# A change to a kernel

A Trainium2 kernel in raw Bass. Each change is traced through the code before it is run; then its result is given, and at the end why.

## The inputs

From the reference program:

~~~python
kernel_name = 'mk_cond_resid_d4_seqx_r2_c4d35f'
~~~

The reference program's inputs, by name, type and shape:

~~~text
x: float32 [16, 512, 512]
cond_1024: float32 [16, 512]
L0_cond_W1: float32 [512, 512]
L0_cond_b1: float32 [512]
L0_cond_W2: float32 [512, 512]
L0_cond_b2: float32 [512]
L1_cond_Wx: float32 [512, 512]
L1_cond_Wh: float32 [512, 512]
L1_cond_b: float32 [512]
L2_cond_W_f: float32 [512, 512]
L2_cond_b_f: float32 [512]
L2_cond_W_i: float32 [512, 512]
L2_cond_b_i: float32 [512]
L2_cond_W_h: float32 [512, 512]
L2_cond_b_h: float32 [512]
L3_cond_base_layer: float32 [512, 512]
L3_cond_w1: float32 [512, 512]
L3_cond_b1: float32 [512]
L3_cond_w2: float32 [512, 8192]
L3_cond_b2: float32 [8192]
L3_cond_ln_g: float32 [512]
L3_cond_ln_b: float32 [512]
~~~

## The kernel

This version passes the check below. Parts that the changes do not touch are left out, as marked.

~~~python
from contextlib import ExitStack
import concourse.bass as bass
from concourse import mybir
P = 128
B, T, D = 16, 512, 512
C = D // P
TS = 32
NBLK = T // TS
TOK = B * TS
RANK = 8
PADB = 32
EPS2 = 1e-8
# ... lines 13 to 16 left out
F32, F32R, F16, I32 = mybir.dt.float32, mybir.dt.float32r, mybir.dt.float16, mybir.dt.int32
ALU, ACT, AX = mybir.AluOpType, mybir.ActivationFunctionType, mybir.AxisListType
HEAD = 4
QUOTA = 6
# ... lines 21 to 23 left out
LAST_GROUPS = [("f", 0), ("i", 0), ("c", 0), ("f", 1), ("i", 1), ("c", 1), ("f", 2), ("i", 2), ("f", 3), ("i", 3), ("c", 2), ("c", 3)]
# ... lines 25 to 49 left out
def build(nc, x, cond, W1, b1, W2, b2, Wx, Wh, bx, Wf, bf, Wi, bi, Wc, bc, base, w1, c1, w2, c2, ln_g, ln_b, out):
    with ExitStack() as keep:
        def sb(name, shape, dt=F32):
            return keep.enter_context(nc.sbuf_tensor(name, shape, dt))
        ident = sb("ident", [P, P])
        condT = sb("condT", [P, C, PADB])
        x2_d, g_d, n_d = (nc.dram_tensor(s, [B, P, C, T], F32, kind="Internal").ap() for s in ("x2_d", "g_d", "n_d"))
        xa_d = nc.dram_tensor("xa_d", [RANK, B, D], F32, kind="Internal").ap()
        xb_d = nc.dram_tensor("xb_d", [B, 2 * RANK, D], F32, kind="Internal").ap()
        xnat = sb("xnat", [P, C, D])
        xnew = sb("xnew", [P, C, TOK])
        xt0 = sb("xt0", [P, C, TOK])
# ... lines 62 to 70 stand in the diff
    return steps[:].rearrange("p t c b -> p (t c b)").rearrange("p (c d) -> p c d", c=C)
def recurrence(nc, v):
# ... lines 73 to 78 stand in the diff
        def ps(name, shape):
            return ctx.enter_context(nc.psum_tensor(name, shape, F32))
        def sem(name):
# ... lines 82 to 94 stand in the diff
        with ExitStack() as early:
            stage = [early.enter_context(nc.sbuf_tensor(f"stage{e}", [P, C, D], F32)) for e in range(2)]
# ... lines 97 to 103 stand in the diff
        bank = [ps(f"bank{i}", [P, TOK]) for i in range(4)]
        trb = [ps(f"trb{i}", [P, TOK]) for i in range(2)]
        recb, aux = ps("recb", [P, TOK]), ps("aux", [P, TOK])
        rec = recb[:, 0:C * 2 * B].rearrange("p (c a b) -> p c a b", c=C, a=2)
        turned = recb[:, 2 * P:3 * P]
        lrp = [aux, bank[0], aux, bank[1]]
# ... lines 110 to 114 left out
        raw = {"1": by_chunk(hbuf), "2": by_chunk(xw[1]), "f": stage[0][:], "i": stage[1][:],
               "c": gates[:, 0:C]}
        wT1, wT2, wx, wh, w1h = xt[1][:], gn[:], xt[0][:], gates[:, 0:C], by_chunk(xw[1])
        ring = [flat(stage[0][:]), flat(stage[1][:]), flat(gates[:, 0:C])]
        c2s = gn
        lr = [rbuf[:, e, :].rearrange("p (r d) -> p r d", r=RANK) for e in range(2)]
        crow, cent, ae = sb("crow", [B, D]), sb("cent", [B, D]), sb("ae", [B, D])
        lng, lnb = sb("lng", [B, D]), sb("lnb", [B, D])
        row = sb("row", [1, 3, D])
# ... lines 124 to 127 left out
        hT, hgT = sb("hT", [P, C, PADB]), sb("hgT", [P, C, PADB])
        (d_cond, d_w1, d_w2, d_wx, d_wh, d_f, d_i, d_c, d_rows, d_ln, d_h1, d_bias, d_c2) = (
            sem("p_" + s) for s in "d_cond d_w1 d_w2 d_wx d_wh d_f d_i d_c d_rows d_ln d_h1 d_bias d_c2".split())
        d_ring, d_lr = [sem(f"p_d_ring{e}") for e in range(3)], [sem(f"p_d_lr{e}") for e in range(2)]
        (s_id, s_one, s_pad, s_cols, s_colsT, s_wt, s_w1T, s_w1Tv, s_w2T, s_w2Tv, s_z, s_zc, s_v, s_sg, s_turn, s_turned, s_ln, s_ae,
         s_mx, s_amx, s_wh, s_wxh, s_wxl, s_wt3, s_w3h, s_w3l, s_hyp, s_lr) = (
# ... lines 134 to 139 stand in the diff
        (s_tr, s_x1, s_x1h, s_x1l, s_mv, s_xp, s_xw, s_rec, s_pre0, s_pre, s_h, s_hs, s_x2, s_x2h, s_x2l, s_f, s_i, s_c, s_fs, s_is,
         s_gs, s_r, s_fr, s_in, s_g, s_n, s_h0) = (
            sem("r_" + s) for s in ("s_tr s_x1 s_x1h s_x1l s_mv s_xp s_xw s_rec s_pre0 s_pre s_h s_hs s_x2 s_x2h s_x2l s_f s_i s_c s_fs s_is "
                                    "s_gs s_r s_fr s_in s_g s_n s_h0").split())
        UP = C
        def cnt(j, per, pos):
            i, q = j
            return i * (2 * per) + (q * per + pos)
# ... lines 148 to 151 left out
        FIRST, LAST = (0, 0), (NBLK // 2 - 1, 1)
        def first(j, n=0):
# ... lines 154 to 156 left out
        def _(sp):
            def load_x(t0):
                for a in range(C):
                    sp.dma_start(xnat[:, a, :], x[a * P // TS:(a + 1) * P // TS, bass.ds(t0, TS), :]).then_inc(d_x, 16)
            def spill(dst, src, b, m, done):
                sp.dma_start(dst[:, :, m, bass.ds(b[0] * (2 * TS) + b[1] * TS, TS)].rearrange("b p t -> p b t"),
                             src.rearrange("p (b t) -> p b t", t=TS)).then_inc(done, 16)
# ... lines 164 to 167 left out
            def spill_gn(b, m):
                sp.wait_ge(s_g, cnt(b, C, UP + m + 1))
# ... lines 170 to 182 left out
            def weight(dst, src, done):
                sp.dma_start(dst, src.rearrange("(c p) d -> p c d", p=P)).then_inc(done, 16)
# ... lines 185 to 193 left out
            def factors_out(g):
                sp.wait_ge(s_lr, g + 1)
                for e in range(C):
                    src, d0 = lr[g % 2][e * PADB:e * PADB + B], (g % 2 * C + e) * (D // RANK)
# ... lines 198 to 219 left out
            sp.wait_ge(s_wh, 8)
# ... lines 221 to 224 left out
            for g in range(C):
                for e in range(C):
                    q = g * C + e
                    sp.dma_start(c2s[e * PADB:(e + 1) * PADB, g, :],
                                 as_row(v["c2"][q * D:(q + 1) * D]).to_broadcast([PADB, D])).then_inc(d_c2, 16)
# ... lines 230 to 236 left out
            load_x(3 * TS)
            factors_out(C - 1)
            spill_x2(FIRST)
            with sp.Fori(0, NBLK // 2 - 2) as i:
                for j, ahead in (((i, 1), 4), ((i + 1, 0), 5)):
                    middle(j, i * (2 * TS) + ahead * TS)
                    head(nxt(j))
            i = NBLK // 2 - 2
            middle((i, 1), 0)
            head((i + 1, 0))
            middle((i + 1, 0), None)
            head(LAST)
# ... lines 249 to 263 stand in the diff
                sp.wait_ge(s_n, cnt(LAST, C, UP + m + 1))
                spill(n_d, n_last[:, m, :], LAST, m, d_last)
            sp.wait_ge(d_x, 16 * C * (NBLK + 1))
            for e in range(2):
                sp.wait_ge(d_lr[e], 16 * C * 3)
            sp.wait_ge(d_bias, 64)
        @block.tensor
        def _(pe):
            def transpose(p, m, a):
                if m == 0 and a == 0:
                    pe.wait_ge(d_x, cnt(p, 16 * C, 16 * C))
                if a == 0 and (m >= 2 or not first(p)):
                    pe.wait_ge(s_x1, cnt(p, C, m - 1))
                done = nc.tensor.transpose(trb[m % 2][:, a * P:(a + 1) * P], xnat[:, a, m * P:(m + 1) * P], ident[:])
                if a == C - 1:
                    done.then_inc(s_tr, 1)
            def step(j, t):
                pe.wait_ge(s_hs, cnt(j, TS, t + 1))
# ... lines 282 to 289 left out
            def left_by_pass(n, b):
                kind, m = GROUPS[3 * C + n]
                pe.wait_ge({"f": s_fs, "i": s_is, "c": s_n}[kind], cnt(b, C, m + 1))
# ... lines 293 to 350 left out
            def first_block():
                at = 0
# ... lines 353 to 372 left out
            def steps(j, lo, hi, l2=True, prep=True):
                b = prv(j) if not first(j) else None
                for t in range(lo, hi):
# ... lines 376 to 378 left out
                    at, end = t * QUOTA, (t + 1) * QUOTA
# ... lines 380 to 485 left out
        def _(act):
# ... lines 487 to 514 left out
            def gate(b, kind, m, n=None):
                n = GROUPS.index((kind, m)) if n is None else n
                made, done, buf = (s_f, s_fs, fbuf) if kind == "f" else (s_i, s_is, ibuf)
# ... lines 518 to 520 left out
            def forget_share(b, m):
                act.wait_ge(s_fr, cnt(b, C, UP + m + 1))
                if first(b, NBLK - 1):
                    dst = g_last[:, m, :]
                else:
                    act.wait_ge(d_g[m % 2], cnt(b, 16 * C // 2, 16 * (m // 2) + 16))
                    dst = gst[:, m % 2, :]
# ... lines 528 to 577 left out
            for c in range(C):
                nc.scalar.copy(split["x"][0][:, c, :], wx[:, c, :]).then_inc(s_wxh, 1)
# ... lines 580 to 591 left out
            act.wait_ge(s_wh, 8)
            act.reg_load(unscale, whs[0:1, 3:4].bitcast(I32))
# ... lines 594 to 598 left out
            with act.Fori(0, NBLK // 2 - 1) as i:
                sigmoid_table()
                for j in ((i, 1), (i + 1, 0)):
                    steps(j, HEAD, TS)
                    steps(nxt(j), 0, HEAD)
            sigmoid_table()
            steps(LAST, HEAD, TS, prep=False)
# ... lines 606 to 625 stand in the diff
                pool.wait_ge(s_x1h, cnt(p, C, m + 1))
                nc.gpsimd.tensor_tensor(x1lo[:, m, :], xnew[:, m, :], x1hi[:, m, :].bitcast(F32), ALU.subtract).then_inc(s_x1l, 1)
            def x2_low(b, m):
                pool.wait_ge(s_x2h, cnt(b, C, m + 1))
                nc.gpsimd.tensor_tensor(x2lo[:, m, :], xt[b[1]][:, m, :], x2hi[:, m, :].bitcast(F32), ALU.subtract).then_inc(s_x2l, 1)
            def add_h(j, s):
                pool.wait_ge(s_h, cnt(j, 2 * TS, 2 * STAGE * (s + 1)))
                if s == 0:
                    pool.wait_ge(s_mv, cnt(j, C, C))
                xs = xt[j[1]][:].rearrange("p c (b t) -> p c b t", t=TS)[:, :, :, s * STAGE:(s + 1) * STAGE]
                nc.gpsimd.tensor_tensor(xs, xs, hbuf[:, s * STAGE:(s + 1) * STAGE].rearrange("p t c b -> p c b t"), ALU.add).then_inc(s_x2, 1)
            def shares(b, m):
                pool.wait_ge(s_r, cnt(b, C * PIECES, PIECES * (m + 1)))
                nc.gpsimd.tensor_tensor(ibuf[:, m % 2, :], ibuf[:, m % 2, :], rbuf[:, m % 2, :], ALU.mult).then_inc(s_in, 1)
                forget_part(b, m)
# ... lines 641 to 648 stand in the diff
                    shares(prv(b), C - 1)
                for m in range(C):
                    x2_low(b, m)
            def middle(j, l2=True, prep=True):
                p = nxt(nxt(j))
                b = prv(j) if not first(j) else None
# ... lines 655 to 658 left out
                if l2:
                    shares(b, 0)
                if prep:
                    x1_low(p, 1)
                if l2:
                    shares(b, 1)
# ... lines 665 to 672 left out
            nc.gpsimd.memset(ident[:], 0.0).then_inc(s_id, 1)
# ... lines 674 to 677 left out
            for c in range(C):
                pool.wait_ge(s_wxh, c + 1)
                nc.gpsimd.tensor_tensor(split["x"][1][:, c, :], wx[:, c, :], split["x"][0][:, c, :].bitcast(F32), ALU.subtract).then_inc(s_wxl, 1)
# ... lines 681 to 683 left out
            nc.gpsimd.partition_all_reduce(whs[:, 1:2], whs[:, 0:1], P, bass.bass_isa.ReduceOp.max).then_inc(s_amx, 1)
# ... lines 685 to 687 left out
            head((0, 1), l2=False)
            with pool.Fori(0, NBLK // 2 - 1) as i:
                for j in ((i, 1), (i + 1, 0)):
                    middle(j)
                    head(nxt(j))
            middle(LAST, prep=False)
# ... lines 694 to 704 stand in the diff
                dve.wait_ge(s_tr, cnt(p, C, m + 1))
                if not first(p):
                    dve.wait_ge(s_mv, cnt(prv(p), C, m + 1))
                    dve.wait_ge(s_x1l, cnt(prv(p), C, C if first(p, 1) else m + 1))
                nc.vector.tensor_tensor(xnew[:, m, :].rearrange("p (b t) -> p b t", t=TS), trb[m % 2][:].rearrange("p (b t) -> p b t", t=TS),
                                        gate2[:, m, :].unsqueeze(2).to_broadcast([P, B, TS]), ALU.mult).then_inc(s_x1, 1)
            def gate_sum(b, m):
                dve.wait_ge(s_fs, cnt(b, C, UP + m + 1))
                dve.wait_ge(s_is, cnt(b, C, UP + m + 1))
                dve.wait_ge(s_in, cnt(b, C, UP + m - 1))
                dve.wait_ge(s_fr, cnt(b, C, UP + m - 1))
                nc.vector.scalar_tensor_tensor(rbuf[:, m % 2, :], fbuf[:, m % 2, :], EPS2, ibuf[:, m % 2, :], ALU.add, ALU.add).then_inc(s_gs, 1)
# ... lines 717 to 721 left out
            def new_info(b, m, n=None):
                n = GROUPS.index(("c", m)) if n is None else n
                dve.wait_ge(s_c, cnt(b, C, UP + m + 1))
                dve.wait_ge(s_in, cnt(b, C, UP + m + 1))
                if first(b, NBLK - 1):
                    dst = n_last[:, m, :]
                else:
                    dve.wait_ge(d_n[m % 2], cnt(b, 16 * C // 2, 16 * (m // 2) + 16))
                    dst = nst[:, m % 2, :]
                nc.vector.scalar_tensor_tensor(dst, bank[n % 4][:], bias["c"][:, m:m + 1], ibuf[:, m % 2, :],
                                               ALU.add, ALU.mult).then_inc(s_n, 1)
# ... lines 733 to 749 left out
            def factors(g):
# ... lines 751 to 754 left out
                nc.vector.tensor_tensor(lr[g % 2], lrp[g][:].rearrange("p (d r) -> p r d", r=RANK),
                                        c2s[:, g, :].rearrange("p (d r) -> p r d", r=RANK), ALU.add).then_inc(s_lr, 1)
# ... lines 757 to 771 left out
            def steps(j, lo, hi, l2=True, prep=True, early=DVE_EARLY, late=DVE_LATE, work=work):
                for t in range(lo, hi):
                    if t == 0:
                        dve.wait_ge(s_xw, cnt(j, C, C))
                    dve.wait_ge(s_rec, cnt(j, TS, t + 1))
                    nc.vector.tensor_tensor(pre0[:], rec[:, :, 0, :], xw[j[1]][:, t], ALU.add).then_inc(s_pre0, 1)
                    dve.wait_ge(s_pre0, cnt(j, TS, t + 1))
                    nc.vector.tensor_tensor(pre[:], rec[:, :, 1, :], pre0[:], ALU.add).then_inc(s_pre, 1)
                    for item in early.get(t, []):
                        work(j, t, item, l2, prep)
                    dve.wait_ge(s_h, cnt(j, 2 * TS, 2 * t + 2))
# ... lines 783 to 788 stand in the diff
            for n, s in enumerate((s_c, s_fs, s_is, s_fr, s_in, s_g, s_n)):
                nc.vector.memset(pre0[:, 0, n:n + 1], 0.0).then_inc(s, UP)
            for n, s in enumerate(d_g + d_n):
                nc.vector.memset(pre0[:, 1, n:n + 1], 0.0).then_inc(s, 16)
            dve.wait_ge(d_cond, 16)
            nc.vector.tensor_reduce(stat[:, 0:1], crow[:], axis=AX.X, op=ALU.add).then_inc(s_ln, 1)
            dve.wait_ge(s_ln, 1)
            nc.vector.scalar_tensor_tensor(cent[:], stat[:, 0:1].to_broadcast([B, D]), -1.0 / D, crow[:], ALU.mult, ALU.add).then_inc(s_ln, 1)
            dve.wait_ge(s_cols, 1)
            dve.wait_ge(s_pad, 2)
            nc.vector.tensor_copy(condT[:, :, 0:B], cols).then_inc(s_colsT, 1)
            dve.wait_ge(s_ln, 3)
            nc.vector.tensor_scalar(stat[:, 2:3], stat[:, 1:2], 1.0 / D, LN_EPS, ALU.mult, ALU.add).then_inc(s_ln, 1)
# ... lines 802 to 807 left out
            nc.vector.tensor_tensor(hg[:], z, sg[:], ALU.mult).then_inc(s_v, 1)
# ... lines 809 to 815 left out
            nc.vector.scalar_tensor_tensor(cent[:], cent[:], stat[:, 0:1], lng[:], ALU.mult, ALU.mult).then_inc(s_ln, 1)
            dve.wait_ge(s_ln, 7)
            nc.vector.tensor_tensor(ae[:], cent[:], lnb[:], ALU.add).then_inc(s_ae, 1)
            dve.wait_ge(s_turn, 2)
            by_batch = turned.rearrange("p (c b) -> p c b", c=C)[:, :, 0:B]
            nc.vector.tensor_scalar(gate2[:], by_batch, 2.0, None, ALU.add).then_inc(s_turned, 1)
# ... lines 822 to 827 left out
            nc.vector.tensor_reduce(whs[:, 0:1], wh, axis=AX.XY, op=ALU.max, apply_absolute_value=True).then_inc(s_mx, 1)
            for m in range(2, C):
                dve.wait_ge(s_x1h, m + 1)
                nc.vector.tensor_tensor(x1lo[:, m, :], xnew[:, m, :], x1hi[:, m, :].bitcast(F32), ALU.subtract).then_inc(s_x1l, 1)
            dve.wait_ge(s_amx, 1)
            nc.vector.tensor_scalar(whs[:, 2:3].bitcast(I32), whs[:, 1:2].bitcast(I32), 0x7F800000, None, ALU.bitwise_and).then_inc(s_wh, 1)
            dve.wait_ge(s_wh, 1)
            nc.vector.tensor_scalar(whs[:, 0:1], whs[:, 2:3], 2.0 ** -100, 2.0 ** 120, ALU.max, ALU.min).then_inc(s_wh, 1)
            dve.wait_ge(s_wh, 2)
            nc.vector.tensor_scalar(whs[:, 3:4], whs[:, 0:1], 2.0 ** -14, None, ALU.mult).then_inc(s_wh, 1)
            nc.vector.tensor_scalar(whs[:, 1:2].bitcast(I32), whs[:, 0:1].bitcast(I32), -1, 254 << 23, ALU.mult, ALU.add).then_inc(s_wh, 1)
# ... lines 839 to 847 stand in the diff
            nc.vector.tensor_scalar(sbx[:], sbx[:], whs[:, 2:3], None, ALU.mult).then_inc(s_wh, 1)
            dve.wait_ge(s_turn, 3)
            nc.vector.tensor_scalar(h0wh[:], by_batch, whs[:, 2:3], None, ALU.mult).then_inc(s_turned, 1)
            dve.wait_ge(s_xw, C)
            dve.wait_ge(s_turned, 3)
            nc.vector.tensor_tensor(xw[0][:, 0], xw[0][:, 0], h0wh[:], ALU.add).then_inc(s_h0, 1)
            dve.wait_ge(s_h0, 1)
            steps(FIRST, 0, TS, early=DVE_FIRST_EARLY, late=DVE_FIRST_LATE, work=lambda j, t, item, l2, prep: first_work(item))
            steps((0, 1), 0, HEAD, early={}, late=DVE_SECOND_LATE, work=lambda j, t, item, l2, prep: first_work(item))
            with dve.Fori(0, NBLK // 2 - 1) as i:
                for j in ((i, 1), (i + 1, 0)):
                    steps(j, HEAD, TS)
                    steps(nxt(j), 0, HEAD)
            steps(LAST, HEAD, TS, prep=False)
            for m in range(C // 2, C):
                dve.wait_ge(s_x2h, cnt(LAST, C, m + 1))
                nc.vector.tensor_tensor(x2lo[:, m, :], xt[1][:, m, :], x2hi[:, m, :].bitcast(F32), ALU.subtract).then_inc(s_lowd, 1)
# ... lines 865 to 894 stand in the diff
            return ctx.enter_context(nc.sbuf_tensor(name, shape, dt))
        def ps(name, shape):
            return ctx.enter_context(nc.psum_tensor(name, shape, F32))
        def sem(name):
            return ctx.enter_context(nc.semaphore(name))
        NT = T // P
        PAIR = 2 * RANK
# ... lines 902 to 911 stand in the diff
        xa = sb("xa", [P, C, B, PAIR], F32R)
        xag = [sb(f"xag{q}", [P, C, 3 * GRP], F32R) for q in range(2)]
        xbr = [sb(f"xbr{q}", [YR, D]) for q in range(2)]
# ... lines 915 to 921 stand in the diff
        d_xa = sem("t_d_xa")
        d_g, d_n, d_x, d_xb = ([sem(f"t_d_{s}{q}") for q in range(2)] for s in ("g", "n", "x", "xb"))
        d_out = [sem(f"t_d_out{t}") for t in range(NT)]
        (s_zero, s_xat, s_xah, s_xal, s_xag, s_P, s_S, s_u, s_xp, s_H, s_x3, s_x3h, s_lowd, s_lowp, s_xbh, s_xbl,
         s_yp, s_yh, s_yl, s_op, s_o) = (
            sem("t_" + s) for s in ("s_zero s_xat s_xah s_xal s_xag s_P s_S s_u s_xp s_H s_x3 s_x3h s_lowd s_lowp s_xbh s_xbl "
                                    "s_yp s_yh s_yl s_op s_o").split())
        def cnt(b, per, pos):
            i, q = b
            return i * (2 * per) + (q * per + pos)
        def nxt(b):
            return (b[0], 1) if b[1] == 0 else (b[0] + 1, 0)
        def number(b):
            return b[0] * 2 + b[1]
# ... lines 936 to 939 left out
        def _(sp):
            streams = ((gin, g_d, d_g), (nin, n_d, d_n), (xin, x2_d, d_x))
            def load(q, b):
                for dst, src, done in streams:
                    sp.dma_start(dst[q], src[bass.ds(b, 1)].rearrange("a p c t -> (a p) c t")).then_inc(done[q], 16)
            def load_factor(q, b):
                for g in range(3):
                    sp.dma_start(grp(xbr[q], g), xb_d[bass.ds(b, 1), :, :].rearrange("a r d -> (a r) d")).then_inc(d_xb[q], 16)
            def load_ahead(b):
                sp.wait_ge(s_P, cnt(b, C, C))
                sp.wait_ge(s_S, cnt(b, C, C))
                sp.wait_ge(s_u, cnt(b, C, C))
                sp.wait_ge(s_xp, cnt(b, C, C))
# ... lines 953 to 955 left out
            def store(b):
                for t in range(NT):
                    sp.wait_ge(s_o, cnt(b, NT, NT + t + 1))
                    sp.dma_start(out[bass.ds(number(b), 1), t * P:(t + 1) * P, :].rearrange("a p d -> (a p) d"), oout[:, t, :]).then_inc(d_out[t], 16)
            sp.dma_start(xar[:], xa_d.rearrange("r b d -> (r b) d")).then_inc(d_xa, 16)
            sp.wait_ge(d_x2, 16 * C * NBLK)
            sp.dma_start(xin[1], x2_d[1]).then_inc(d_x[1], 16)
# ... lines 963 to 965 left out
            sp.wait_ge(d_last, 16 * 2 * C)
# ... lines 967 to 972 left out
            for q in range(2):
                store((B // 2 - 2, q))
            for q in range(2):
                store((B // 2 - 1, q))
            for t in range(NT):
# ... lines 978 to 997 stand in the diff
                nc.vector.tensor_tensor(X[b[1]][:, m, :], X[b[1]][:, m, :], U[b[1]][:, m, :], ALU.add).then_inc(s_x3, 1)
            def x3_low(b, m):
                dve.wait_ge(s_x3h, cnt(b, C, m + 1))
                nc.vector.tensor_tensor(x3lo[b[1]][:, m, :], X[b[1]][:, m, :], x3hi[b[1]][:, m, :].bitcast(F32), ALU.subtract).then_inc(s_lowd, 1)
            def factor_low(b):
                dve.wait_ge(s_xbh, cnt(b, 1, 1))
                nc.vector.tensor_tensor(grp(xbs[b[1]], 1), grp(xbr[b[1]], 1), grp(xbs[b[1]], 1).bitcast(F32), ALU.subtract).then_inc(s_xbl, 1)
            def y_low(b):
                dve.wait_ge(s_yh, cnt(b, 1, 1))
                nc.vector.tensor_tensor(grp(ys[b[1]], 2), grp(yp[b[1]], 2), grp(ys[b[1]], 2).bitcast(F32), ALU.subtract).then_inc(s_yl, 1)
            def body(b, ahead=True, behind=None):
                for m in range(C):
                    if ahead:
                        scans(nxt(b), m)
                    sum_u(b, m)
                    if m == 1 and behind:
                        y_low(behind)
                    if m == C - 1:
                        factor_low(b)
# ... lines 1017 to 1036 stand in the diff
                body((i, 1), True, (i, 0))
                body((i + 1, 0), True, (i, 1))
            body((B // 2 - 1, 1), False, (B // 2 - 1, 0))
            y_low((B // 2 - 1, 1))
        @block.gpsimd
        def _(pool):
            def times_n(b, m):
                q = b[1]
                if m == 0:
                    pool.wait_ge(d_n[q], b[0] * 16 + 16)
                pool.wait_ge(s_S, cnt(b, C, m + 1))
                nc.gpsimd.tensor_tensor(U[q][:, m, :], nin[q][:, m, :], Sb[:, m % 2, :], ALU.mult).then_inc(s_u, 1)
            def add_P(b, m):
                q = b[1]
                if m == 0:
                    pool.wait_ge(d_x[q], b[0] * 16 + 16)
                pool.wait_ge(s_P, cnt(b, C, m + 1))
                nc.gpsimd.tensor_tensor(X[q][:, m, :], xin[q][:, m, :], Pb[:, m % 2, :], ALU.add).then_inc(s_xp, 1)
            def x3_low(b, m):
                pool.wait_ge(s_x3h, cnt(b, C, m + 1))
                nc.gpsimd.tensor_tensor(x3lo[b[1]][:, m, :], X[b[1]][:, m, :], x3hi[b[1]][:, m, :].bitcast(F32), ALU.subtract).then_inc(s_lowp, 1)
            def body(b, ahead=True, before=None):
                if before:
                    pool.wait_ge(s_x3, cnt(before, C, C))
                    pool.wait_ge(s_lowd, cnt(before, LOW_BY_DVE, LOW_BY_DVE))
                for m in range(C):
                    if ahead:
                        times_n(nxt(b), m)
                        add_P(nxt(b), m)
                    if m >= LOW_BY_DVE:
# ... lines 1067 to 1074 stand in the diff
            for m in range(C):
                times_n((0, 1), m)
                add_P((0, 1), m)
            with pool.Fori(0, B // 2 - 1) as i:
                body((i, 1), True, (i, 0))
                body((i + 1, 0), True, (i, 1))
            body((B // 2 - 1, 1), False)
        @block.scalar
        def _(act):
            def free(b):
                act.wait_ge(s_op, cnt(b, NT, NT))
            def x3_high(b, m):
                act.wait_ge(s_x3, cnt(b, C, m + 1))
                nc.scalar.copy(x3hi[b[1]][:, m, :], X[b[1]][:, m, :]).then_inc(s_x3h, 1)
            def factor_high(b):
                act.wait_ge(d_xb[b[1]], b[0] * 48 + 48)
                nc.scalar.copy(xbs[b[1]][:], xbr[b[1]][:]).then_inc(s_xbh, 1)
            def factor_groups(b):
                nc.scalar.copy(xag[b[1]][:].rearrange("p c (g r) -> p c g r", r=GRP)[:, :, :, 0:PAIR],
                               xa[:, :, bass.ds(number(b), 1), :].to_broadcast([P, C, 3, PAIR])).then_inc(s_xag, 1)
            def y_high(b):
                act.wait_ge(s_yp, cnt(b, 1, 1))
                nc.scalar.copy(ys[b[1]][:], yp[b[1]][0:YR, :]).then_inc(s_yh, 1)
            def put_out(b, t):
                act.wait_ge(s_op, cnt(b, NT, 2 * NT + t + 1))
                act.wait_ge(d_out[t], number(b) * 16 + 16)
                nc.scalar.copy(oout[:, t, :], outp[t][:]).then_inc(s_o, 1)
            def body(b, behind=None):
                free(b)
                factor_groups(b)
                factor_high(b)
                for m in range(C):
                    x3_high(b, m)
                    if m == 0 and behind:
                        y_high(behind)
                    for t in ({2: (0,), 3: (1, 2, 3)}.get(m, ()) if behind else ()):
                        put_out(behind, t)
            act.wait_ge(s_xat, 1)
            nc.scalar.copy(xa[:, :, :, 0:RANK], xat[:].rearrange("p c r b -> p c b r")).then_inc(s_xah, 1)
            act.wait_ge(s_yl, 2)
            act.wait_ge(s_xal, 1)
            body((0, 0))
            with act.Fori(0, B // 2 - 1) as i:
                body((i, 1), (i, 0))
                body((i + 1, 0), (i, 1))
            body((B // 2 - 1, 1), (B // 2 - 1, 0))
            y_high((B // 2 - 1, 1))
            for t in range(NT):
                put_out((B // 2 - 1, 1), t)
        @block.tensor
        def _(pe):
            def product(b, t):
                q = b[1]
                pe.wait_ge(s_o, cnt(b, NT, t + 1))
                tok = slice(t * P, (t + 1) * P)
                for m in range(C):
                    for e, (a, w) in enumerate(((x3hi[q], bhi), (x3lo[q], bhi), (x3hi[q], blo))):
                        nc.tensor.matmul(outp[t][:], a[:, m, tok], w[:, m, :], start=(m == 0 and e == 0), stop=False)
            def low_rank(b, t):
                q = b[1]
                nc.tensor.matmul(outp[t][:], ys[q][:, t * P:(t + 1) * P], xbs[q][:], start=False, stop=True).then_inc(s_op, 1)
# ... lines 1136 to 1139 left out
            with pe.Fori(0, B // 2) as i:
                for q in range(2):
# ... lines 1142 to 1144 left out
                    pe.wait_ge(s_lowd, cnt(b, LOW_BY_DVE, LOW_BY_DVE))
                    pe.wait_ge(s_lowp, cnt(b, C - LOW_BY_DVE, C - LOW_BY_DVE))
# ... lines 1147 to 1179 left out
~~~

## The check

Each version is built for the chip and then run in the instruction-level simulator with its race detector on. The run must end, and the outputs must be finite and agree with the reference within bounds. A version can fail by a data race, a semaphore race, a deadlock, NaN or inf, wrong values, a read of memory that it has not written, or a refusal by the build. The simulator fills memory that was never written with NaN and refuses most reads of bytes that still belong to an earlier tile.

## Change 1, to the kernel above

~~~diff
--- before.py
+++ after.py
@@ -62,9 +62,13 @@
         xw = [sb(f"xw{q}", [P, TS, C, B]) for q in range(2)]
         hbuf = sb("hbuf", [P, TS, C, B])
         wx_hi, wx_lo = sb("wx_hi", [P, C, D], F32R), sb("wx_lo", [P, C, D], F32R)
+        U0, X0 = sb("U0", [P, C, T]), sb("X0", [P, C, T])
+        Sb, Pb = sb("Sb", [P, 2, T]), sb("Pb", [P, 2, T])
+        const = sb("const", [P, 2])
         gin, nin, xin, braw = [xnew[:], by_chunk(xw[0])], [by_chunk(hbuf), by_chunk(xw[1])], [xt0[:], xnat[:]], xnat[:]
         bhi, blo = wx_hi, wx_lo
         d_x2, d_last = (keep.enter_context(nc.semaphore(s)) for s in ("d_x2", "d_last"))
+        one, zero = (const[:, e:e + 1].to_broadcast([P, T]) for e in range(2))
         recurrence(nc, locals())
         tail(nc, locals())
 def by_chunk(steps):
@@ -73,6 +77,7 @@
     x, ident, condT = v["x"], v["ident"], v["condT"]
     x2_d, g_d, n_d, xa_d, xb_d = (v[k] for k in "x2_d g_d n_d xa_d xb_d".split())
     xnat, xnew, xw, hbuf, gin, nin, xin, braw, bhi, blo = (v[k] for k in "xnat xnew xw hbuf gin nin xin braw bhi blo".split())
+    U0, X0, Sb, Pb, const, one, zero = (v[k] for k in "U0 X0 Sb Pb const one zero".split())
     with ExitStack() as ctx:
         def sb(name, shape, dt=F32):
             return ctx.enter_context(nc.sbuf_tensor(name, shape, dt))
@@ -82,13 +87,13 @@
             return ctx.enter_context(nc.semaphore(name))
         split = {k: (sb(f"{k}_hi", [P, C, D], F32R), sb(f"{k}_lo", [P, C, D], F32R)) for k in "fic"}
         split["x"] = v["wx_hi"], v["wx_lo"]
-        wh_hi, wh_lo = sb("wh_hi", [P, C, D], F16), sb("wh_lo", [P, C, D], F16)
+        wh_hi, wh_lo = (b[:].bitcast(F16).rearrange("p e (f d) -> p (e f) d", d=D) for b in (Sb, Pb))
         whs = sb("whs", [P, 4])
         sbx = sb("sbx", [P, C])
         bias = {k: sb(f"bias_{k}", [P, C]) for k in "fic"}
         h0wh = sb("h0wh", [P, C, B])
         gate2 = sb("gate2", [P, C, B])
-        xt = [v["xt0"], sb("xt1", [P, C, TOK])]
+        xt = [v["xt0"], U0]
         with ExitStack() as late:
             g_last, n_last = (late.enter_context(nc.sbuf_tensor(s, [P, C, TOK], F32)) for s in ("g_last", "n_last"))
         x1hi, x1lo = sb("x1hi", [P, C, TOK], F32R), sb("x1lo", [P, C, TOK], F32R)
@@ -97,7 +102,7 @@
         x2hi, x2lo = sb("x2hi", [P, C, TOK], F32R), sb("x2lo", [P, C, TOK], F32R)
         hs = sb("hs", [P, C, 2, B], F16)
         pre0, pre = sb("pre0", [P, C, B]), sb("pre", [P, C, B])
-        gates, gn = sb("gates", [P, 6, TOK]), sb("gn", [P, 4, TOK])
+        gates, gn = sb("gates", [P, 6, TOK]), X0
         fbuf, ibuf, rbuf = gates[:, 0:2], gates[:, 2:4], gates[:, 4:6]
         gst, nst = gn[:, 0:2], gn[:, 2:4]
         warm = sb("warm", [P, 1])
@@ -134,6 +139,8 @@
             sem("p_" + s) for s in ("s_id s_one s_pad s_cols s_colsT s_wt s_w1T s_w1Tv s_w2T s_w2Tv s_z s_zc s_v s_sg s_turn s_turned s_ln s_ae "
                                     "s_mx s_amx s_wh s_wxh s_wxl s_wt3 s_w3h s_w3l s_hyp s_lr").split())
         d_x2, d_last = v["d_x2"], v["d_last"]
+        d_early0 = [sem(f"r_d_early{n}") for n in range(3)]
+        s_gc, s_nc, s_xc, s_bS, s_bP, s_bu, s_bx, s_bH = (sem("r_" + s) for s in "s_gc s_nc s_xc s_bS s_bP s_bu s_bx s_bH".split())
         d_x, d_early, d_base = (sem("r_" + s) for s in "d_x d_early d_base".split())
         s_b2, s_bh, s_lowd = (sem("r_" + s) for s in "s_b2 s_bh s_lowd".split())
         d_g, d_n = ([sem(f"r_d_{s}{e}") for e in range(2)] for s in "gn")
@@ -249,15 +256,17 @@
             middle(LAST, None)
             sp.wait_ge(d_x2, 16 * C * (NBLK - 1))
             spill_x2(LAST)
-            weight(braw, v["base"], d_base)
             for m in range(2, C):
                 spill_gn(prv(LAST), m)
             for e in range(2):
                 sp.wait_ge(d_g[e], 16 * (C // 2 * (NBLK - 1) + 1))
                 sp.wait_ge(d_n[e], 16 * (C // 2 * (NBLK - 1) + 1))
             early = T - TS
-            for b, dst, src in ((0, gin, g_d), (0, nin, n_d), (0, xin, x2_d), (1, gin, g_d), (1, nin, n_d)):
-                sp.dma_start(dst[b][:, :, 0:early], src[b, :, :, 0:early]).then_inc(d_early, 16)
+            for n, (dst, src) in enumerate(((gin, g_d), (nin, n_d), (xin, x2_d))):
+                sp.dma_start(dst[0][:, :, 0:early], src[0, :, :, 0:early]).then_inc(d_early0[n], 16)
+            weight(braw, v["base"], d_base)
+            for dst, src in ((gin, g_d), (nin, n_d)):
+                sp.dma_start(dst[1][:, :, 0:early], src[1, :, :, 0:early]).then_inc(d_early, 16)
             for m in range(C):
                 sp.wait_ge(s_g, cnt(LAST, C, UP + m + 1))
                 spill(g_d, g_last[:, m, :], LAST, m, d_last)
@@ -606,20 +615,27 @@
             for m in range(C):
                 x2_high(LAST, m)
             forget_share(prv(LAST), C - 1)
+            def last_cols(m):
+                act.wait_ge(s_g, UP + C * (NBLK - 1) + m + 1)
+                for b in range(2):
+                    done = nc.scalar.copy(gin[b][:, m, T - TS:], g_last[:, m, b * TS:(b + 1) * TS])
+                done.then_inc(s_gc, 1)
             for kind, m in LAST_GROUPS[:-2]:
                 if kind != "c":
                     gate(LAST, kind, m, LAST_GROUPS.index((kind, m)))
                 if kind == "i" and m:
                     forget_share(LAST, m - 1)
-                if (kind, m) == ("c", 0):
+                if (kind, m) == ("i", 2):
+                    act.wait_ge(d_early0[0], 16)
+                    act.wait_ge(d_early, 32)
+                    last_cols(0)
+                    last_cols(1)
                     for c in range(C):
                         act.wait_ge(s_b2, c + 1)
                         nc.scalar.copy(bhi[:, c, :], braw[:, c, :]).then_inc(s_bh, 1)
+            last_cols(2)
             forget_share(LAST, C - 1)
-            act.wait_ge(d_early, 80)
-            act.wait_ge(s_g, UP + C * NBLK)
-            for b in range(2):
-                nc.scalar.copy(gin[b][:, :, T - TS:], g_last[:, :, b * TS:(b + 1) * TS])
+            last_cols(3)
         @block.gpsimd
         def _(pool):
             def x1_low(p, m):
@@ -641,8 +657,6 @@
             def forget_part(b, m):
                 pool.wait_ge(s_r, cnt(b, C * PIECES, PIECES * (m + 1)))
                 nc.gpsimd.tensor_tensor(fbuf[:, m % 2, :], fbuf[:, m % 2, :], rbuf[:, m % 2, :], ALU.mult).then_inc(s_fr, 1)
-            def first_end(dst, src, b):
-                nc.gpsimd.tensor_copy(dst[:, :, T - TS:], src[:, :, b * TS:(b + 1) * TS])
             def head(j, l2=True):
                 b = prv(j)
                 if l2:
@@ -694,11 +708,30 @@
             for m in range(C // 2):
                 x2_low(LAST, m)
             shares(prv(LAST), C - 1)
-            for m in range(C - 1):
-                shares(LAST, m)
-            pool.wait_ge(d_early, 80)
-            first_end(xin[0], xt[1], 0)
+            def first_u(m):
+                if m == 0:
+                    pool.wait_ge(d_x2, 16 * C * NBLK)
+                    pool.wait_ge(s_x2h, C * NBLK)
+                    pool.wait_ge(s_lowd, C // 2)
+                pool.wait_ge(s_nc, m + 1)
+                pool.wait_ge(s_bS, m + 1)
+                nc.gpsimd.tensor_tensor(U0[:, m, :], nin[0][:, m, :], Sb[:, m % 2, :], ALU.mult).then_inc(s_bu, 1)
+            def first_x(m):
+                pool.wait_ge(s_xc, 1)
+                pool.wait_ge(s_bP, m + 1)
+                nc.gpsimd.tensor_tensor(X0[:, m, :], xin[0][:, m, :], Pb[:, m % 2, :], ALU.add).then_inc(s_bx, 1)
+            shares(LAST, 0)
+            shares(LAST, 1)
+            pool.wait_ge(d_early0[2], 16)
+            nc.gpsimd.tensor_copy(xin[0][:, :, T - TS:], xt[1][:, :, 0:TS]).then_inc(s_xc, 1)
+            shares(LAST, 2)
+            for m in range(2):
+                first_u(m)
+                first_x(m)
             forget_part(LAST, C - 1)
+            for m in range(2, C):
+                first_u(m)
+                first_x(m)
         @block.vector
         def _(dve):
             def x1_gated(p, m):
@@ -783,6 +816,8 @@
                     nc.vector.tensor_tensor(hs[:, :, 1, :], hbuf[:, t], hs[:, :, 0, :], ALU.subtract).then_inc(s_hs, 1)
                     for item in late.get(t, []):
                         work(j, t, item, l2, prep)
+            nc.vector.memset(const[:, 0:1], 1.0)
+            nc.vector.memset(const[:, 1:2], 0.0)
             nc.vector.memset(condT[:], 0.0).then_inc(s_pad, 1)
             nc.vector.memset(aeT[:], 0.0).then_inc(s_pad, 1)
             nc.vector.memset(hs[:], 0.0).then_inc(s_hs, 1)
@@ -839,9 +874,9 @@
             dve.wait_ge(s_wh, 4)
             nc.vector.tensor_scalar(whs[:, 2:3], whs[:, 1:2], 2.0 ** 14, None, ALU.mult).then_inc(s_wh, 1)
             dve.wait_ge(s_wh, 5)
-            nc.vector.tensor_scalar(wh_hi[:], wh, whs[:, 2:3], None, ALU.mult).then_inc(s_wh, 1)
+            nc.vector.tensor_scalar(wh_hi, wh, whs[:, 2:3], None, ALU.mult).then_inc(s_wh, 1)
             dve.wait_ge(s_wh, 6)
-            nc.vector.scalar_tensor_tensor(wh_lo[:], wh, whs[:, 2:3], wh_hi[:], ALU.mult, ALU.subtract).then_inc(s_wh, 1)
+            nc.vector.scalar_tensor_tensor(wh_lo, wh, whs[:, 2:3], wh_hi, ALU.mult, ALU.subtract).then_inc(s_wh, 1)
             dve.wait_ge(s_z, 3)
             nc.vector.tensor_copy(zs[:], z).then_inc(s_zc, 1)
             dve.wait_ge(d_bias, 16)
@@ -865,30 +900,61 @@
             for t in range(HEAD):
                 for item in DVE_EARLY.get(t, []) + DVE_LATE.get(t, []):
                     work(nxt(LAST), t, item, True, False)
-            dve.wait_ge(d_base, 16)
-            for c in range(C):
-                at = slice(c * P, (c + 1) * P)
-                nc.vector.scalar_tensor_tensor(braw[:, c, at], ident[:], 2.0, braw[:, c, at], ALU.mult, ALU.add).then_inc(s_b2, 1)
+            def last_cols(m):
+                if m == 0:
+                    dve.wait_ge(d_early0[1], 16)
+                    dve.wait_ge(d_early, 32)
+                dve.wait_ge(s_n, UP + C * (NBLK - 1) + m + 1)
+                for b in range(2):
+                    done = nc.vector.tensor_copy(nin[b][:, m, T - TS:], n_last[:, m, b * TS:(b + 1) * TS])
+                done.then_inc(s_nc, 1)
+            def first_scans(m):
+                dve.wait_ge(s_gc, m + 1)
+                if m >= 2:
+                    dve.wait_ge(s_bu, m - 1)
+                nc.vector.tensor_tensor_scan(Sb[:, m % 2, ::-1], gin[0][:, m, ::-1], zero, 1.0, ALU.mult, ALU.add).then_inc(s_bS, 1)
+                if m >= 2:
+                    dve.wait_ge(s_bx, m - 1)
+                nc.vector.tensor_tensor_scan(Pb[:, m % 2, :], gin[0][:, m, :], zero, condT[:, m, 0:1], ALU.mult, ALU.add).then_inc(s_bP, 1)
+            def first_sum(m):
+                dve.wait_ge(s_bu, m + 1)
+                nc.vector.tensor_tensor_scan(U0[:, m, :], one, U0[:, m, :], 0.0, ALU.mult, ALU.add).then_inc(s_bH, 1)
+                dve.wait_ge(s_bx, m + 1)
+                dve.wait_ge(s_bH, m + 1)
+                nc.vector.tensor_tensor(X0[:, m, :], X0[:, m, :], U0[:, m, :], ALU.add)
             for m in range(C):
                 gate_sum(LAST, m)
                 recip(LAST, m, 0, PIECES)
-                if m == 0:
-                    for c in range(C):
-                        dve.wait_ge(s_bh, c + 1)
-                        nc.vector.tensor_tensor(blo[:, c, :], braw[:, c, :], bhi[:, c, :].bitcast(F32), ALU.subtract)
                 if m < 2:
                     new_info(LAST, m, LAST_GROUPS.index(("c", m)))
-            new_info(LAST, C - 2, LAST_GROUPS.index(("c", C - 2)))
+                if m == 1:
+                    dve.wait_ge(d_base, 16)
+                    for c in range(C):
+                        at = slice(c * P, (c + 1) * P)
+                        nc.vector.scalar_tensor_tensor(braw[:, c, at], ident[:], 2.0, braw[:, c, at], ALU.mult, ALU.add).then_inc(s_b2, 1)
+                if m == 2:
+                    last_cols(0)
+                    last_cols(1)
+                    first_scans(0)
+                    first_scans(1)
+            new_info(LAST, 2, LAST_GROUPS.index(("c", 2)))
             dve.wait_ge(s_r, C * PIECES * NBLK)
             nc.vector.tensor_tensor(ibuf[:, 1, :], ibuf[:, 1, :], rbuf[:, 1, :], ALU.mult).then_inc(s_in, 1)
-            new_info(LAST, C - 1, LAST_GROUPS.index(("c", C - 1)))
-            dve.wait_ge(d_early, 80)
-            dve.wait_ge(s_n, UP + C * NBLK)
-            for b in range(2):
-                nc.vector.tensor_copy(nin[b][:, :, T - TS:], n_last[:, :, b * TS:(b + 1) * TS])
+            new_info(LAST, 3, LAST_GROUPS.index(("c", 3)))
+            last_cols(2)
+            last_cols(3)
+            first_scans(2)
+            first_sum(0)
+            first_sum(1)
+            first_scans(3)
+            dve.wait_ge(s_bh, C)
+            first_sum(2)
+            first_sum(3)
+            for c in range(C):
+                nc.vector.tensor_tensor(blo[:, c, :], braw[:, c, :], bhi[:, c, :].bitcast(F32), ALU.subtract)
 def tail(nc, v):
     condT, out, ident = v["condT"], v["out"], v["ident"]
-    gin, nin, xin, bhi, blo = (v[k] for k in "gin nin xin bhi blo".split())
+    gin, nin, xin, bhi, blo, U0, X0, Sb, Pb, one, zero = (v[k] for k in "gin nin xin bhi blo U0 X0 Sb Pb one zero".split())
     x2_d, g_d, n_d, xa_d, xb_d, d_x2, d_last = (v[k] for k in "x2_d g_d n_d xa_d xb_d d_x2 d_last".split())
     with ExitStack() as ctx:
         def sb(name, shape, dt=F32):
@@ -902,10 +968,8 @@
         GRP = 32
         YR = 2 * GRP + PAIR
         LOW_BY_DVE = 2
-        one, zero = sb("one", [P, T]), sb("zero", [P, T])
-        Sb, Pb = sb("Sb", [P, 2, T]), sb("Pb", [P, 2, T])
-        U = [sb(f"U{q}", [P, C, T]) for q in range(2)]
-        X = [sb(f"X{q}", [P, C, T]) for q in range(2)]
+        U = [U0, sb("U1", [P, C, T])]
+        X = [X0, sb("X1", [P, C, T])]
         x3hi = [sb(f"x3hi{q}", [P, C, T], F32R) for q in range(2)]
         x3lo = [sb(f"x3lo{q}", [P, C, T], F32R) for q in range(2)]
         xar = sb("xar", [P, D])
@@ -915,7 +979,7 @@
         xbs = [sb(f"xbs{q}", [YR, D], F32R) for q in range(2)]
         ys = [sb(f"ys{q}", [YR, T], F32R) for q in range(2)]
         oout = sb("oout", [P, NT, D])
-        start = sb("start", [P, NT + 5])
+        start = sb("start", [P, 32])
         yp = [ps(f"yp{q}", [P, T]) for q in range(2)]
         outp = [ps(f"outp{i}", [P, D]) for i in range(NT)]
         xat = ps("xat", [P, C, RANK, B])
@@ -978,20 +1042,18 @@
                 sp.wait_ge(d_out[t], 16 * (B + 1))
         @block.vector
         def _(dve):
-            def scans(b, m, first=False):
+            def scans(b, m):
                 q = b[1]
-                if m == 0 and not first:
+                if m == 0:
                     dve.wait_ge(d_g[q], b[0] * 16 + 16)
-                if m >= 2 or not first:
-                    dve.wait_ge(s_u, cnt(b, C, m - 1))
-                nc.vector.tensor_tensor_scan(Sb[:, m % 2, ::-1], gin[q][:, m, ::-1], zero[:], 1.0, ALU.mult, ALU.add).then_inc(s_S, 1)
-                if m >= 2 or not first:
-                    dve.wait_ge(s_xp, cnt(b, C, m - 1))
-                nc.vector.tensor_tensor_scan(Pb[:, m % 2, :], gin[q][:, m, :], zero[:], condT[:, m, bass.ds(number(b), 1)],
+                dve.wait_ge(s_u, cnt(b, C, m - 1))
+                nc.vector.tensor_tensor_scan(Sb[:, m % 2, ::-1], gin[q][:, m, ::-1], zero, 1.0, ALU.mult, ALU.add).then_inc(s_S, 1)
+                dve.wait_ge(s_xp, cnt(b, C, m - 1))
+                nc.vector.tensor_tensor_scan(Pb[:, m % 2, :], gin[q][:, m, :], zero, condT[:, m, bass.ds(number(b), 1)],
                                              ALU.mult, ALU.add).then_inc(s_P, 1)
             def sum_u(b, m):
                 dve.wait_ge(s_u, cnt(b, C, m + 1))
-                nc.vector.tensor_tensor_scan(U[b[1]][:, m, :], one[:], U[b[1]][:, m, :], 0.0, ALU.mult, ALU.add).then_inc(s_H, 1)
+                nc.vector.tensor_tensor_scan(U[b[1]][:, m, :], one, U[b[1]][:, m, :], 0.0, ALU.mult, ALU.add).then_inc(s_H, 1)
             def add_sum(b, m):
                 dve.wait_ge(s_xp, cnt(b, C, m + 1))
                 dve.wait_ge(s_H, cnt(b, C, m + 1))
@@ -1017,20 +1079,15 @@
                     add_sum(b, m)
                     if 0 < m <= LOW_BY_DVE:
                         x3_low(b, m - 1)
-            nc.vector.memset(one[:], 1.0).then_inc(s_o, NT)
-            nc.vector.memset(zero[:], 0.0).then_inc(s_op, 2 * NT)
-            for n, s in enumerate(d_out + d_g + d_n + d_x[:1]):
-                nc.vector.memset(start[:, n:n + 1], 0.0).then_inc(s, 16)
-            dve.wait_ge(s_op, 2 * NT)
-            for m in range(C):
-                scans((0, 0), m, True)
-                dve.wait_ge(s_P, m + 1)
-                dve.wait_ge(d_x[0], 16)
-                nc.vector.tensor_tensor(X[0][:, m, :], xin[0][:, m, :], Pb[:, m % 2, :], ALU.add).then_inc(s_xp, 1)
+            ups = [(s, 16) for s in d_out + d_g + d_n + d_x[:1]] + [(s, C) for s in (s_S, s_P, s_u, s_xp, s_H, s_x3)] + [(s_o, NT), (s_op, 2 * NT)]
+            for n, (s, up) in enumerate(ups):
+                nc.vector.memset(start[:, n:n + 1], 0.0).then_inc(s, up)
+            for m in range(LOW_BY_DVE):
+                x3_low((0, 0), m)
             dve.wait_ge(s_xah, 1)
             nc.vector.tensor_tensor(xa[:, :, :, RANK:PAIR], xat[:].rearrange("p c r b -> p c b r"),
                                     xa[:, :, :, 0:RANK].bitcast(F32), ALU.subtract).then_inc(s_xal, 1)
-            body((0, 0), False)
+            factor_low((0, 0))
             for m in range(C):
                 scans((0, 1), m)
             with dve.Fori(0, B // 2 - 1) as i:
@@ -1067,8 +1124,6 @@
                         x3_low(b, m)
             for q in range(2):
                 nc.gpsimd.memset(xbr[q][:], 0.0).then_inc(s_zero, 1)
-            for m in range(C):
-                times_n((0, 0), m)
             nc.gpsimd.memset(xag[0][:].bitcast(F32), 0.0).then_inc(s_yl, 1)
             nc.gpsimd.memset(xag[1][:].bitcast(F32), 0.0).then_inc(s_yl, 1)
             body((0, 0), False)
~~~

### Trace

1. Hunks in order.
 - Build scope: adds `U0`, `X0`, `Sb`, `Pb`, `const` and the broadcasts `one`, `zero`.
 - Recurrence: `wh_hi`/`wh_lo` become F16 views of `Sb`/`Pb`, `xt[1]` becomes `U0`, `gn` becomes `X0`; eleven new semaphores.
 - SP: early loads split over `d_early0[0..2]` and `d_early`; the load of `braw` moves after the first three.
 - Act: `last_cols` per chunk, with `bhi` copies moved to `("i", 2)`.
 - Pool: `first_u`, `first_x` for batch 0.
 - DVE: `last_cols`, `first_scans`, `first_sum`; `blo` at the end.
 - Tail: `one`, `zero`, `Sb`, `Pb` and the first `U`, `X` dropped; semaphores preset by memsets; batch 0's scans and sums removed; a new DVE prologue.

2. Shapes. TOK = 16*32 = 512 = T, so `U0` [P,4,512] fits `xt[1]`, and `X0` fits `gn`. `Sb` [P,2,512] fp32 viewed as F16 is [P,2,1024], rearranged to [P,4,512], the old shape of `wh_hi`. Space: 8+8+4+4 KiB moves out of the recurrence into the kept scope, so growth there is only `const`; the tail loses `one` and `zero` (4 KiB).

3. Are `one` and `zero` written before use? Two DVE memsets carry no increment, but the next one increments `s_pad`, and DVE later passes `dve.wait_ge(s_pad, 2)`. The scans come far behind that.

4. Does `Sb` overwrite `wh_hi` while PE still needs it? `first_scans(0)` follows `steps(LAST, HEAD, TS, prep=False)`, whose final trip waits `s_rec` for step 32. The PE lines of `step` are left out; on what is printed, the recurrence is over by then.

5. Does `first_u(0)` overwrite live data of `xt[1]`? Readers include the spill (`d_x2, 16 * C * NBLK`), Act's high copy (`s_x2h, C * NBLK` = 64, and cnt(LAST,4,4) = 56+4+4 = 64), DVE's low part (`s_lowd, C // 2`) and, on Pool itself, its low part `x2_low(LAST, m)` and its copy to `xin[0]`, same partitions and earlier on the queue. Each core takes its share of successive instructions in order, so that write-after-read holds.

6. Does `first_x(0)` overwrite `gst` while a spill reads it? Pool has passed `d_early0[2]`, a DMA that SP issues only after waiting for `d_g[e]` and `d_n[e]` at 16*(2*15+1). Ordered.

7. Can the end of the recurrence lock? Act runs f0, i0, f1, i1, share 0, f2, i2, share 1, then `last_cols(0)`, `last_cols(1)` and the `bhi` copies on `s_b2`. DVE produces `s_b2` at m == 1, before it waits for `s_gc`. DVE's m == 3 needs f3 and i3, which follow those copies. `first_scans(2)` needs `s_gc` 3 (share 2, from Pool's `shares(LAST, 2)`) and `s_bu` 1, `s_bx` 1, which need `s_nc` 1, `s_bS` 1, `s_bP` 1, besides the waits of the `m == 0` branch and `s_xc` 1. `first_scans(3)` needs `s_gc` 4, hence Pool's `forget_part(LAST, C - 1)`, which sits after `first_x(1)` and needs nothing from that scan. The count for `s_g` is 4+60+m+1, equal to cnt(LAST,4,4+m+1) = 56+4+4+m+1. This part moves to its end.

8. Tail presets: `(s, C) for s in (s_S, s_P, s_u, s_xp, s_H, s_x3)` puts each at 4, as if batch (0,0) were done. Pool's first increment of `s_u` is in `times_n((0, 1), 0)`, behind `s_S` ≥ 5, thus behind DVE's memsets. No mixing of increments there. `s_x3h` is not among the presets.

9. Who raises `s_x3h` for batch (0,0)? DVE now starts, after the memsets, with
 `for m in range(LOW_BY_DVE): x3_low((0, 0), m)`,
 and `x3_low` begins `dve.wait_ge(s_x3h, cnt(b, C, m + 1))`, that is 0*8 + 0*4 + 1 = 1. The increment is in Act's `x3_high`, called only from Act's `body`.

10. When does Act reach `body((0, 0))`? Its printed, unbroken sequence is: wait `s_xat` 1; copy into `xa`, raising `s_xah`; `act.wait_ge(s_yl, 2)`; `act.wait_ge(s_xal, 1)`; then `body((0, 0))`. `s_yl` 2 comes from Pool's two `xag` memsets, now preceded only by the `xbr` memsets, so it arrives.

11. Who raises `s_xal`? The DVE `tensor_tensor(xa[:, :, :, RANK:PAIR], ...)` with `.then_inc(s_xal, 1)`. In the new order it stands after the `x3_low` loop. Could that DVE instruction overtake the blocked wait? The Trainium skill's PSUM page says VectorE's queue is strict FIFO, and the wait stands earlier in the same instruction stream. It cannot.

12. The cycle: DVE waits at `s_x3h` ≥ 1 (value 0) for Act's `x3_high((0, 0), 0)`; Act waits at `s_xal` ≥ 1 (value 0) for a DVE instruction behind that wait. Before the change, DVE did the `xa` subtraction first and only then `body((0, 0), False)`, where `x3_low` was called; the removed lines held no wait on Act's body. Could a left-out line raise either? The tail's Act and DVE program orders around this point are fully printed; the hidden PE and SP lines would have to increment a semaphore meaning Act's or DVE's own result, and nothing printed suggests it.

13. Remaining places. Pool's `body((0, 0), False)` then stalls at its `x3_low`, also on `s_x3h`; PE stalls on `s_lowd` at the latest. Nothing else breaks the cycle.

14. Weighing: the recurrence and its new first-batch work trace as ordered and finishing. The tail's prologue then has a wait cycle between DVE and Act that does not depend on timing. The forecast is a deadlock at the start of the tail.

Verdict before the run: it deadlocks (chance of passing: 4 in 100).

### Result

The version failed with a data race.

~~~text
RaceCondition: Single-core race (core 0)
WRITE(U0) without proper synchronization with prior op READ(U0) which is Pool instruction #332, but this WRITE is only synchronized with Pool instructions through #331.
Prior Instruction I-7506 :  PL TensorCopy wait:S[r_d_early2]>=16 out=[dt.float32@xt0_set+480:[[2048, 128], [512, 4], [1, 32]]] in=[dt.float32@U0_set:[[2048, 128], [512, 4], [1, 32]]]  update:S[r_s_xc]++1
Current Instruction I-7516 :  PL TensorTensor wait:S[r_s_bS]>=1 out=[dt.float32@U0_set:[[2048, 128], [1, 512]]] in=[dt.float32@hbuf_set:[[2048, 128], [1, 512]], dt.float32@Sb_set:[[1024, 128], [1, 512]]] op=AluOpType.mult  update:S[r_s_bu]++1
~~~

## Trying a fix

The message names a READ of `U0` by Pool instruction #332, I-7506, the copy of `xt[1]` into `xin[0]` that raises `s_xc`. The WRITE is I-7516, `first_u(0)`, ordered only through #331. The change made `xt[1]` and `U0` one buffer. `first_u` waits for `d_x2`, `s_x2h`, `s_lowd`, `s_nc` and `s_bS`, none of which follows that copy; only `first_x` waits for `s_xc`, one instruction too late. Step 5 took queue order for enough. The repair must put `s_xc` at 1 before the first write of `U0`; the `m == 0` branch covers all four chunks. No second unordered overwrite is seen in the printed new code. A separate fault is certain from steps 9 to 12: `x3_low((0, 0), m)` waits for `s_x3h` ahead of the subtraction that raises `s_xal`, so the loop must follow it.

~~~diff
--- before.py
+++ after.py
@@ -714,4 +714,5 @@
                     pool.wait_ge(s_x2h, C * NBLK)
                     pool.wait_ge(s_lowd, C // 2)
+                    pool.wait_ge(s_xc, 1)
                 pool.wait_ge(s_nc, m + 1)
                 pool.wait_ge(s_bS, m + 1)
@@ -1083,9 +1084,9 @@
             for n, (s, up) in enumerate(ups):
                 nc.vector.memset(start[:, n:n + 1], 0.0).then_inc(s, up)
-            for m in range(LOW_BY_DVE):
-                x3_low((0, 0), m)
             dve.wait_ge(s_xah, 1)
             nc.vector.tensor_tensor(xa[:, :, :, RANK:PAIR], xat[:].rearrange("p c r b -> p c b r"),
                                     xa[:, :, :, 0:RANK].bitcast(F32), ALU.subtract).then_inc(s_xal, 1)
+            for m in range(LOW_BY_DVE):
+                x3_low((0, 0), m)
             factor_low((0, 0))
             for m in range(C):
~~~

`s_xc` is raised by an earlier Pool instruction, so its wait orders the copy's read before `first_u(0)` and cannot lock. In the tail, `s_xal` now rises before DVE waits for `s_x3h`, so Act reaches `x3_high`. No count or allocation changes. The remaining risk is a later race hidden by this one, likely where `Pb` replaces `wh_lo` or in left-out PE and SP lines. The printed counts agree, so a pass is expected. Chance of passing: 82 in 100.

The patched version failed with a data race.

~~~text
RaceCondition: Single-core race (core 0)
WRITE(xbr0) without proper synchronization with prior op READ(n_last) that updates d_last to 32, but this WRITE only waited on d_last >= 0. The prior op is SDMA packets on HWDGE queue of SP (qSPDynamicHW) engines 0,1,2,3,4,5,6,7,8,9,10,11,12,13,14,15 (#333 on engine 0).
Prior Instruction I-430 :  SP DMACopy wait:S[r_s_n]>=65 out=[dt.float32@n_d_set+480:[[2048, 128], [262144, 16], [1, 32]]] in=[dt.float32@n_last_set:[[2048, 128], [32, 16], [1, 32]]] queue=qSPDynamicHW mode=Copy oob_is_err=True cce_op=AluOpType.bypass single_packet=False ant_dge_precooked=True  update:S[d_last]+=16
Current Instruction I-9640 :  PL Memset out=[dt.float32@xbr0_set:[[512, 80], [1, 512]]] mode=Const constant=0  update:S[t_s_zero]++1
~~~

### A second try, on top of the first

The first fault is gone: the run is past `first_u(0)`, and a race that it hid now shows. The READ of `n_last` is I-430, the spill that takes `d_last` to 32; the WRITE is Pool's memset of `xbr0`, I-9640, with `d_last` at 0. The change moved buffers out of both scopes. Counted from the recurrence's scope, `g_last` and `n_last` now span about 48.6 to 64.6 KiB. In the tail `xar` starts at 48, `xa` at 50, `xag` at 54, `xbr` at 57 and `xbs` at 61 KiB. The eight last spills raise `d_last` to `16 * 2 * C`, and Pool never waits for that; SP waits only after loading `xar`. Pool must wait before its memsets. A second wait ahead of the `xar` load also covers `xar`, `xa` and `xbs` without leaning on ring order.

~~~diff
--- before.py
+++ after.py
@@ -1023,4 +1023,5 @@
                     sp.wait_ge(s_o, cnt(b, NT, NT + t + 1))
                     sp.dma_start(out[bass.ds(number(b), 1), t * P:(t + 1) * P, :].rearrange("a p d -> (a p) d"), oout[:, t, :]).then_inc(d_out[t], 16)
+            sp.wait_ge(d_last, 16 * 2 * C)
             sp.dma_start(xar[:], xa_d.rearrange("r b d -> (r b) d")).then_inc(d_xa, 16)
             sp.wait_ge(d_x2, 16 * C * NBLK)
@@ -1125,4 +1126,6 @@
                         x3_low(b, m)
             for q in range(2):
+                if q == 0:
+                    pool.wait_ge(d_last, 16 * 2 * C)
                 nc.gpsimd.memset(xbr[q][:], 0.0).then_inc(s_zero, 1)
             nc.gpsimd.memset(xag[0][:].bitcast(F32), 0.0).then_inc(s_yl, 1)
~~~

All eight spills are issued before the recurrence ends, so `d_last` reaches 128 and neither wait can lock. Pool's wait covers `xbr` and `xag`; SP's covers `xar` and, through `d_xa`, `xa`. `U1`, `X1`, `x3hi` and `x3lo` end at 48 KiB, below `g_last`. The deadlock predicted for the tail has not yet been tested by a run, though its cycle is cut; left-out PE and SP lines remain the main risk. Chance of passing: 82 in 100.

The patched version passed the check.

The run confirms both new `d_last` waits together and the tail past its cycle; the patched version was not run on a chip. The Pool wait cures the reported race. The SP wait was not tested alone; together they give up overlap between the last spills and the tail's first load and memsets. The first try's "No second unordered overwrite is seen in the printed new code" was false: the new layout put `xbr` over `n_last`. The second try's words "with `d_last` at 0" misread the message: "only waited on d_last >= 0" says that the memset was ordered behind no count of `d_last`, not what value it held. That SP's wait also covers `xa` and `xbs` through `d_xa` rests on lines that are left out.

## Why change 1 failed

For the first race, the deciding rule comes from the message: Pool's issue order does not count as ordering for a write after a read. Before the change `xt[1]` was a buffer of its own, and Pool wrote nothing into it after that copy. On a chip this pair looks harmless. Both operands start at partition 0, so one core serves the same 16 partitions in both, and the Trainium skill's GPSIMD page says a core starts the next instruction only after finishing its share of the last.

The second race is over reused space. The end of the recurrence does not wait for a DMA still reading its source; Pool's memset has to be ordered behind that read, and here a wait for the DMA's semaphore at its full count does it. Before the change `n_last` ended near 80.6 KiB and `xbr` began at 85, so the memset was clear of it. `xar`, at 76, already overlapped `n_last`; SP's added wait orders that load without resting on ring order, which holds only within one queue of one DMA engine.

The trace in hindsight. Step 5 met the first pair and closed it wrongly: "Each core takes its share of successive instructions in order, so that write-after-read holds." That is a fair account of the cores, but the check also demands a semaphore. Listing the waits in `first_u` would have shown that none depends on `s_xc`.

Step 2 counted the space that moved but not which buffers would now share it. Placing the tail's buffers against `g_last` and `n_last`, whose spills may still run, would have shown the second race; step 13's "Nothing else breaks the cycle" never reached that question.

Steps 9 to 12 hold on the printed code, though no run shows the hang: the first stopped at a race before it, and the second already had the loop moved. The patched version does not have it: DVE raises `s_xal` before it waits for `s_x3h`. Step 14 called the first-batch work ordered and so forecast only this hang, although a race comes earlier in the program.

To carry over. When a change makes one Pool instruction overwrite a buffer that an earlier Pool instruction reads, look for a wait before the write on the reader's completion semaphore, or on an increment ordered after it, or for an explicit Pool drain between the two; the checker here does not accept queue order, even where the same cores serve both. When it moves buffers between scopes, place the next scope's buffers again and check each against DMAs that may still be in flight.
